# A change to a kernel

A Trainium2 kernel in Tile for eight cores. Each change is traced through the code before it is run; then its result is given, and at the end why.

## The inputs

From the reference program:

~~~python
kernel_name = 'mk_adaln_d1_jaxref_r4_33bfbf'
~~~

The reference program's inputs, by name, type and shape, before any split over the cores:

~~~text
L0_attn_x: bfloat16 [2, 2048, 512]
L0_attn_w_qkv: bfloat16 [1536, 512]
L0_attn_w_swiglu: bfloat16 [4096, 512]
L0_attn_w_out: bfloat16 [512, 2048]
L0_ffn_gate_w: bfloat16 [512, 8]
L0_ffn_w1: bfloat16 [8, 512, 256]
L0_ffn_b1: bfloat16 [8, 256]
L0_ffn_w2: bfloat16 [8, 256, 512]
L0_ffn_b2: bfloat16 [8, 512]
L0_ffn_shared_w1: bfloat16 [512, 512]
L0_ffn_shared_b1: bfloat16 [512]
L0_ffn_shared_w2: bfloat16 [512, 512]
L0_ffn_shared_b2: bfloat16 [512]
L0_c: bfloat16 [2, 512]
L0_wmod: bfloat16 [512, 3072]
~~~

## The kernel

This version passes the check below. Lines that stand in the diff are not repeated here, as marked.

~~~python
import numpy as np
import concourse.bass as bass
import concourse.tile as tile
from concourse import mybir
from concourse.masks import make_identity
from concourse.libnrt import PhysicalAddress, get_dma_mask_from_physical, logical_to_physical_core_id
from contextlib import ExitStack
BF = mybir.dt.bfloat16
F32 = mybir.dt.float32
AF = mybir.ActivationFunctionType
OP = mybir.AluOpType
EPS = 1.1920929e-07
GROUPS = [list(range(8))]
ALL = ("core_a", "core_b", "hbm")
def input_shard_spec():
    return {
        "L0_attn_x": ("core_a", ("core_b", "hbm"), None),
        "L0_attn_w_swiglu": (ALL, None),
        "L0_attn_w_out": (None, ALL),
        "L0_wmod": (None, ALL),
    }
def kernel(tc, ins, outs):
    nc = tc.nc
    out = outs[0]
    x = ins["L0_attn_x"][:]
    c = ins["L0_c"][:]
    w_qkv = ins["L0_attn_w_qkv"][:]
    w_sw = ins["L0_attn_w_swiglu"][:]
    w_out = ins["L0_attn_w_out"][:]
    wmod = ins["L0_wmod"][:]
    gate_w = ins["L0_ffn_gate_w"][:]
    w1 = ins["L0_ffn_w1"][:]
    b1 = ins["L0_ffn_b1"][:]
    w2 = ins["L0_ffn_w2"][:]
    b2 = ins["L0_ffn_b2"][:]
    sw1 = ins["L0_ffn_shared_w1"][:]
# ... lines 37 to 43 stand in the diff
        for r in range(8):
# ... lines 45 to 51 stand in the diff
        cp = st.enter_context(tc.tile_pool(name="const", bufs=1))
# ... lines 53 to 77 stand in the diff
        make_identity(nc, ident[:])
        ones = cp.tile([128, 128], BF, name="ones")
# ... lines 80 to 85 stand in the diff
        nc.gpsimd.affine_select(out=tri[:], in_=ones[:], compare_op=OP.is_ge, fill=0.0,
                                base=0, pattern=[[1, 128]], channel_multiplier=-1)
        identf = cp.tile([128, 128], F32, name="identf")
        warm = mm_tile(name="warm")
        def warm_pe(n):
            for _ in range(n):
                nc.tensor.matmul(warm[:], lhsT=zeros[:, 0:128], rhs=zeros[:], start=True, stop=True)
        def rsqrt(dst, src):
# ... lines 94 to 103 stand in the diff
        wsT = [cp.tile([128, 8, 4, 128], BF, name=f"wsT{i}", tag=f"A{i}") for i in range(4)]
        my_wo = [cp.tile([128, 512], BF, name=f"my_wo{j}") for j in range(2)]
        woT = [cp.tile([128, 8, 512], BF, name=f"woT{j}") for j in range(2)]
        mine = cp.tile([128, 8], F32, name="mine")
        every = cp.tile([128, 8, 8], F32, name="every")
        def ln_stats(mv, src):
            bs = wp.tile([128, 6], F32, name="bs", bufs=4)
            nc.vector.bn_stats(out=bs[:], in_=src)
            nc.vector.bn_aggr(out=mv, in_=bs[:])
        def ln_apply(dst_bf, src, mv, rs):
            nc.vector.tensor_scalar(out=dst_bf, in0=src, scalar1=mv[:, 0:1], scalar2=rs, op0=OP.subtract, op1=OP.mult)
        def layernorm_tile(src, dst_bf):
            mv = wp.tile([128, 2], F32, name="mv", bufs=4)
            ln_stats(mv[:], src)
            rs = wp.tile([128, 1], F32, name="rs", bufs=4)
            nc.vector.tensor_scalar(out=rs[:], in0=mv[:, 1:2], scalar1=1e-5, scalar2=None, op0=OP.add)
            rsqrt(rs[:], rs[:])
# ... lines 121 to 226 stand in the diff
        ssqs = cp.tile([128, 8], F32, name="ssqs")
        w_sb = cp.tile([128, 4, 512], BF, name="w_sb", tag="F")
        wv_sb = cp.tile([128, 4, 512], BF, name="wv_sb", tag="G")
        eq_sb = cp.tile([128, 4, 512], BF, name="eq_sb", tag="S")
# ... lines 231 to 280 stand in the diff
        qps = []
        def q_proj(t):
# ... lines 283 to 289 stand in the diff
            q_norm(t)
        def q_sigmoid(t):
            th = wp.tile([128, 512], F32, name="th", tag="f32t", bufs=3)
            nc.scalar.activation(th[:], qps[t][:], AF.Tanh, scale=qst[:, t:t + 1])
# ... lines 294 to 343 stand in the diff
        brow = cp.tile([20, 128], BF, name="brow")
# ... lines 345 to 353 stand in the diff
        def load_moe():
            for dst in (sws[0:1, 0, 0, 0:1], w1s[0:1, 0, 0, 0:1], w1s[0:1, 4, 0, 0:1], sws[0:1, 1, 0, 0:1], w2s[0:1, 0, 0, 0:1], w2s[0:1, 4, 0, 0:1]):
                nc.gpsimd.memset(dst, 0.0)
            nc.sync.dma_start(sws[:, 0, :, :], sw1.rearrange("(k p) h -> p k h", p=128))
            for e in range(0, 8, 4):
                nc.sync.dma_start(w1s[:, e:e + 4, :, :].rearrange("p e k h -> p (e k) h"), w1[e:e + 4].rearrange("e (k p) h -> p (e k) h", p=128))
            nc.sync.dma_start(sws[:, 1, :, :], sw2.rearrange("(k p) h -> p k h", p=128))
            for e in range(0, 8, 4):
                nc.sync.dma_start(w2s[:, e:e + 4, :, :].rearrange("p e k h -> p (e k) h"), w2[e:e + 4].rearrange("e (k p) h -> p (e k) h", p=128))
        yT = cp.tile([128, 4, 512], BF, name="yT", tag="E")
        crs = cp.tile([128, 8, 8], F32, name="crs")
        crb = cp.tile([128, 8], F32, name="crb")
        car = cp.tile([128, 4, 2, 4], F32, name="car")
        def carries():
            nc.vector.tensor_tensor(out=crs[:], in0=every[:], in1=ctab[:, 0:8].unsqueeze(2).to_broadcast([128, 8, 8]), op=OP.mult)
            nc.vector.tensor_reduce(out=crb[:], in_=crs[:].rearrange("p r f -> p f r"), axis=mybir.AxisListType.X, op=OP.add)
            nc.vector.tensor_tensor(out=car[:].rearrange("p t i b -> p t (i b)"), in0=pre[:].rearrange("p t i b -> p t (i b)"),
                                    in1=crb[:].unsqueeze(1).to_broadcast([128, 4, 8]), op=OP.add)
        def cum(src, t):
            ps = mm_tile((128, 4, 128), name="cum")
# ... lines 374 to 404 stand in the diff
            for i in range(4):
                gps = mm_tile((128, 4, 128), name="gps2")
                ups = mm_tile((128, 4, 128), name="ups")
                for g0, ps in ((4, gps), (0, ups)):
                    for r in range(4):
                        for k in range(4):
                            nc.tensor.matmul(ps[:, r, :], lhsT=wsT[i][:, g0 + r, k, :], rhs=yT[:, k, tok], start=(k == 0), stop=(k == 3))
                sg = wp.tile([128, 4, 128], BF, name="silu", tag="bft", bufs=4)
                nc.scalar.activation(sg[:], gps[:], AF.Silu)
# ... lines 414 to 448 stand in the diff
            nc.vector.tensor_scalar(out=dd[:, 0:1], in0=m8[:, 0:1], scalar1=m8[:, 1:2], scalar2=0.5, op0=OP.subtract, op1=OP.mult)
            nc.scalar.activation(dd[:, 0:1], dd[:, 0:1], AF.Tanh)
            nc.vector.tensor_scalar(out=dd[:, 1:2], in0=dd[:, 0:1], scalar1=-0.5, scalar2=0.5, op0=OP.mult, op1=OP.add)
            nc.vector.tensor_scalar(out=dd[:, 0:1], in0=dd[:, 0:1], scalar1=0.5, scalar2=0.5, op0=OP.mult, op1=OP.add)
            ga = wp.tile([128, 8], F32, name="gaa")
            nc.vector.tensor_scalar(out=ga[:], in0=ls[:], scalar1=m8[:, 0:1], scalar2=dd[:, 0:1], op0=OP.is_equal, op1=OP.mult)
            gb = wp.tile([128, 8], F32, name="gbb")
            nc.vector.tensor_scalar(out=gb[:], in0=ls[:], scalar1=m8[:, 1:2], scalar2=dd[:, 1:2], op0=OP.is_equal, op1=OP.mult)
            nc.vector.tensor_tensor(out=gates[:, t, 0:8], in0=ga[:], in1=gb[:], op=OP.add)
        def gate_transpose(t):
            tp = tp_tile("tpg")
            nc.tensor.transpose(tp[0:9, 0, :], gates[:, t, :], ident[:])
            nc.vector.tensor_copy(gT[0:9, t * 128:(t + 1) * 128], tp[0:9, 0, :])
            if t % 2:
                h = t // 2
                nc.sync.dma_start(gt_d[h], gT[0:8, h * 256:(h + 1) * 256])
                nc.sync.dma_start(gbc[h][:], gt_d[h].unsqueeze(0).to_broadcast([128, 8, 256]))
# ... lines 466 to 497 stand in the diff
        router(1)
        outproj(2)
        hs = cp.tile([128, 20, 512], BF, name="hs", tag="B")
# ... lines 501 to 508 stand in the diff
                        nc.tensor.matmul(ps[:, j, :], lhsT=sws[:, 0, k, (j0 + j) * 128:(j0 + j + 1) * 128], rhs=h2T[:, k, hh], start=(k == 0), stop=(k == 3))
                for j in range(2):
                    nc.scalar.activation(hs[:, 16 + j0 + j, hh], ps[:, j, :], AF.Gelu, bias=bcol[:, 16 + j0 + j:17 + j0 + j])
        def expert1(e, h):
            hh = slice(h * 256, (h + 1) * 256)
            ps = mm_tile((128, 2, 256), name="m1")
            for j in range(2):
                for k in range(4):
                    nc.tensor.matmul(ps[:, j, :], lhsT=w1s[:, e, k, j * 128:(j + 1) * 128], rhs=h2T[:, k, hh], start=(k == 0), stop=(k == 3))
            gl = wp.tile([128, 2, 256], BF, name="gl", bufs=6)
            for j in range(2):
                nc.scalar.activation(gl[:, j, :], ps[:, j, :], AF.Gelu, bias=bcol[:, e * 2 + j:e * 2 + j + 1])
            nc.vector.tensor_tensor(out=hs[:, e * 2:e * 2 + 2, hh], in0=gl[:], in1=gbc[h][:, e:e + 1, :].to_broadcast([128, 2, 256]), op=OP.mult)
        shared1(0)
        outproj(3)
        h2_transpose(2)
        for e in range(8):
            expert1(e, 0)
            if e == 2:
                router(2)
            if e == 3:
# ... lines 530 to 539 stand in the diff
        pieces = [(0, 0, 512), (1, 0, 512), (2, 0, 256), (2, 256, 512), (3, 0, 256), (3, 256, 512)]
        gat = [cp.tile([128, 7, c1 - c0], BF, name=f"gat{i}", tag=f"A{i}" if i < 4 else ("K2", "K1")[i - 4]) for i, (t, c0, c1) in enumerate(pieces)]
        ov = out[:, :, :].rearrange("b (r t p) d -> t p (b r) d", r=4, t=4)
        with tc.collective(replica_groups=GROUPS, shared_outs=[g[:] for g in gat], sems=len(pieces)) as cc:
            for t, c0, c1 in pieces:
                ps = mm_tile((128, c1 - c0), name="m2")
                tok = slice(t * 128, (t + 1) * 128)
                nc.tensor.matmul(ps[:], lhsT=gT[:, tok], rhs=b2s[:, c0:c1], start=True, stop=False)
                for j in range(4):
                    nc.tensor.matmul(ps[:], lhsT=hs[:, 16 + j, tok], rhs=sws[:, 1, j, c0:c1], start=False, stop=False)
                for e in range(8):
# ... lines 551 to 557 stand in the diff
                phys = [logical_to_physical_core_id(base + r, arm.node_id_4) for r in range(8)]
                rank = arm.logical % 8
                me = int(arm) % 128
                if rank == 0:
                    cc.wait_entry_barrier(synchronizes=[g[:] for g in gat])
                    total = sum(bin(get_dma_mask_from_physical(p, me)).count("1") for p in phys[1:])
                    for i, (t, c0, c1) in enumerate(pieces):
                        nc.sync.dma_start(ov[t, :, 0, c0:c1], yo[:, t, c0:c1])
                        cc.wait_inc(cc.sems[i], total, acquire=[gat[i][:]])
                        nc.sync.dma_start(ov[t, :, 1:8, c0:c1], gat[i][:])
                else:
                    root = PhysicalAddress.from_phys(phys[0], node_id=arm.node_id_4)
                    mask = get_dma_mask_from_physical(me, phys[0])
                    for i, (t, c0, c1) in enumerate(pieces):
                        cc.remote_dma(gat[i][:, rank - 1, :], yo[:, t, c0:c1], remote_sem=cc.sems[i],
                                      pid=root.pnc, routing_id=root.rid, dma_engine_mask=mask)
~~~

## The check

Each version is built for the chip and then run in the instruction-level simulator with its race detector on. The run must end, and the outputs must be finite and agree with the reference within bounds. A version can fail by a data race, a semaphore race, a deadlock, NaN or inf, wrong values, a read of memory that it has not written, or a refusal by the build. The simulator fills memory that was never written with NaN and refuses most reads of bytes that still belong to an earlier tile. Tile gives a tile its slot at its first write; tiles of one tag take their slots in the order in which the code first writes them, while other ready work may be reordered; a deadlock over slots is found when the kernel is built.

## Change 1, to the kernel above

~~~diff
--- before.py
+++ after.py
@@ -37,7 +37,6 @@
     sb1 = ins["L0_ffn_shared_b1"][:]
     sw2 = ins["L0_ffn_shared_w2"][:]
     sb2 = ins["L0_ffn_shared_b2"][:]
-    pid = nc.sync.partition_id()
     tab = np.zeros((8, 128, 9), np.float32)
     for p in range(8):
         tab[p, :, 8] = p // 4
@@ -45,7 +44,7 @@
             if r // 4 == p // 4 and r < p:
                 tab[p, :, r] = 1.0
     tab_d = nc.inline_tensor(tab, name="core_tab")
-    gb_d = nc.dram_tensor("gate_rows", [8, 128], F32)
+    gb_d = nc.dram_tensor("gate_rows", [16, 128], F32)
     gt_d = nc.dram_tensor("expert_gates", [2, 8, 256], BF)
     with ExitStack() as st:
         st.enter_context(tc.manual_schedule(engines={mybir.EngineType.PE, mybir.EngineType.Pool, mybir.EngineType.DVE, mybir.EngineType.Activation, mybir.EngineType.SP}))
@@ -53,25 +52,30 @@
         wp = st.enter_context(tc.tile_pool(name="work", bufs=2))
         pp = st.enter_context(tc.tile_pool(name="psum", bufs=2, space=bass.MemoryType.PSUM))
         def mm_tile(shape=(128, 512), name="mm"):
-            return pp.tile(list(shape), F32, name=name, tag="mm", bufs=6)
+            return pp.tile(list(shape), F32, name=name, tag="mm", bufs=5)
         def tp_tile(name="tp"):
-            return pp.tile([128, 8, 128], BF, name=name, tag="tp", bufs=2)
+            return pp.tile([128, 4, 128], BF, name=name, tag="tp", bufs=3)
+        def small_tile(shape, name):
+            full = pp.tile([128, 32], F32, name=name, tag="tp", bufs=3)
+            return full
+        xs = cp.tile([128, 4, 512], BF, name="xs")
+        wk_nat = cp.tile([128, 4, 512], BF, name="wk_nat", tag="G")
         crow = cp.tile([2, 512], BF, name="crow")
         nc.scalar.dma_start(crow[:], c)
-        qn_kv = cp.tile([128, 512], BF, name="qn_kv")
-        qn_q = cp.tile([64, 512], BF, name="qn_q")
-        wq_v = w_qkv.rearrange("(t r c) d -> t r c d", t=3, r=8)
+        nc.sync.dma_start(xs[:, 0, :], x[0, 0:128, :])
         wm = cp.tile([128, 4, 384], BF, name="wm")
         nc.scalar.dma_start(wm[:], wmod.rearrange("(k p) n -> p k n", p=128))
-        for t in (1, 2):
-            nc.sync.dma_start(qn_kv[(t - 1) * 64:t * 64, :], wq_v[t, bass.ds(pid, 1), :, :].rearrange("o c d -> (o c) d"))
-        xs = cp.tile([128, 4, 512], BF, name="xs")
-        nc.scalar.dma_start(xs[:, 0, :], x[0, 0:128, :])
+        nc.sync.dma_start(xs[:, 1, :], x[0, 128:256, :])
+        nc.sync.dma_start(wk_nat[:], w_qkv[512:1024, :].rearrange("(a p) d -> p a d", p=128))
+        pid = nc.sync.partition_id()
         ctab = cp.tile([128, 9], F32, name="ctab")
         nc.sync.dma_start(ctab[:], tab_d[bass.ds(pid, 1), :, :].rearrange("o a b -> (o a) b"))
-        for t in range(1, 4):
+        qn = cp.tile([128, 512], BF, name="qn")
+        wq_v = w_qkv.rearrange("(t r c) d -> t r c d", t=3, r=8)
+        for i, t in enumerate((2, 0)):
+            nc.sync.dma_start(qn[i * 64:(i + 1) * 64, :], wq_v[t, bass.ds(pid, 1), :, :].rearrange("o c d -> (o c) d"))
+        for t in range(2, 4):
             nc.sync.dma_start(xs[:, t, :], x[0, t * 128:(t + 1) * 128, :])
-        nc.sync.dma_start(qn_q[:], wq_v[0, bass.ds(pid, 1), :, :].rearrange("o c d -> (o c) d"))
         sw_nat = cp.tile([128, 4, 512], BF, name="sw_nat", tag="S")
         wo_nat = cp.tile([128, 4, 256], BF, name="wo_nat")
         ident = cp.tile([128, 128], BF, name="ident")
@@ -80,6 +84,8 @@
         nc.vector.memset(ones[:], 1.0)
         zeros = cp.tile([128, 512], BF, name="zeros")
         nc.vector.memset(zeros[:], 0.0)
+        onef = cp.tile([128, 1], F32, name="onef")
+        nc.vector.memset(onef[:], 1.0)
         mhalf = cp.tile([128, 1], F32, name="mhalf")
         nc.vector.memset(mhalf[:], -0.5)
         tri = cp.tile([128, 128], BF, name="tri")
@@ -94,10 +100,9 @@
             nc.gpsimd.tensor_tensor(out=dst, in0=src, in1=mhalf[:].to_broadcast([128, src.shape[1]]), op=OP.pow)
         mymod = cp.tile([128, 6], F32, name="mymod")
         everym = cp.tile([128, 8, 6], F32, name="everym")
-        my_k = cp.tile([128, 4, 64], BF, name="my_k")
         my_v = cp.tile([128, 4, 64], BF, name="my_v")
         my_q = cp.tile([128, 4, 64], BF, name="my_q")
-        wkT = cp.tile([128, 8, 4, 64], BF, name="wkT", tag="K0")
+        wkT = cp.tile([128, 4, 512], BF, name="wkT", tag="K0")
         wvT = cp.tile([128, 8, 4, 64], BF, name="wvT", tag="K1")
         wqT = cp.tile([128, 8, 4, 64], BF, name="wqT", tag="K2")
         my_ws = [cp.tile([128, 4, 128], BF, name=f"my_ws{i}") for i in range(4)]
@@ -121,106 +126,107 @@
             ln_apply(dst_bf, src, mv, rs[:])
         modc = cp.tile([128, 24], F32, name="modc")
         hT = cp.tile([128, 4, 512], BF, name="hT")
-        def transpose_mod(xn, t, ln, dstT, eng):
+        def x_transpose(xn):
             tp = tp_tile("tpx")
             for d in range(4):
                 nc.tensor.transpose(tp[:, d, :], xn[:, d * 128:(d + 1) * 128], ident[:])
+            return tp
+        def modulate(tp, t, ln, dstT, on_act):
             sh, scl = 12 * ln, 12 * ln + 4
             for d in range(4):
                 dst = dstT[:, d, t * 128:(t + 1) * 128]
-                if eng == 0:
+                if d in on_act:
+                    nc.scalar.activation(dst, tp[:, d, :], AF.Identity,
+                                         scale=modc[:, scl + d:scl + d + 1], bias=modc[:, sh + d:sh + d + 1])
+                else:
                     nc.vector.tensor_scalar(out=dst, in0=tp[:, d, :], scalar1=modc[:, scl + d:scl + d + 1],
                                             scalar2=modc[:, sh + d:sh + d + 1], op0=OP.mult, op1=OP.add)
-                else:
-                    nc.scalar.activation(dst, tp[:, d, :], AF.Identity,
-                                         scale=modc[:, scl + d:scl + d + 1], bias=modc[:, sh + d:sh + d + 1])
         cs = ExitStack()
-        cc = cs.enter_context(tc.collective(replica_groups=GROUPS, shared_outs=[everym[:], wkT[:], wvT[:], wqT[:], *[w[:] for w in wsT], *[w[:] for w in woT], every[:]], sems=11))
+        cc = cs.enter_context(tc.collective(replica_groups=GROUPS, shared_outs=[everym[:], wvT[:], wqT[:], *[w[:] for w in wsT], *[w[:] for w in woT], every[:]], sems=10))
         sems = list(cc.sems)
         def send(dst, src, pat):
             s = sems.pop(0)
             inc = cc.remote_dma_broadcast_einops(dst, src, remote_sem=s, repeat=pat)
             cc.wait_inc(s, inc, acquire=[dst])
-        cps = mm_tile((128, 8), "cps")
+        cps = small_tile((128, 8), "cps")
         warm_pe(2)
         for k in range(4):
             nc.tensor.matmul(cps[:, 2 * k:2 * k + 2], lhsT=crow[:, k * 128:(k + 1) * 128], rhs=ident[0:2, 0:2], start=True, stop=True)
         ce = cp.tile([128, 8], F32, name="ce")
-        nc.scalar.activation(ce[:], cps[:], AF.Exp, scale=-1.0)
+        nc.scalar.activation(ce[:], cps[:, 0:8], AF.Exp, scale=-1.0)
         nc.vector.tensor_scalar(out=ce[:], in0=ce[:], scalar1=1.0, scalar2=None, op0=OP.add)
         nc.vector.reciprocal(ce[:], ce[:])
         sc = cp.tile([128, 4, 2], BF, name="sc")
-        nc.vector.tensor_tensor(out=sc[:].rearrange("p a b -> p (a b)"), in0=cps[:], in1=ce[:], op=OP.mult)
-        mps = mm_tile((128, 3, 2), "mps")
-        warm_pe(3)
+        nc.vector.tensor_tensor(out=sc[:].rearrange("p a b -> p (a b)"), in0=cps[:, 0:8], in1=ce[:], op=OP.mult)
+        mps = small_tile((128, 6), "mps")
+        warm_pe(2)
         for i in range(3):
             for k in range(4):
-                nc.tensor.matmul(mps[:, i, :], lhsT=wm[:, k, i * 128:(i + 1) * 128], rhs=sc[:, k, :], start=(k == 0), stop=(k == 3))
-        nc.scalar.activation(mymod[:].rearrange("p (b i) -> p i b", i=3), mps[:], AF.Copy)
-        send(everym[:], mymod[:], "R p f -> S p R f")
-        warm_pe(1)
+                nc.tensor.matmul(mps[:, 2 * i:2 * i + 2], lhsT=wm[:, k, i * 128:(i + 1) * 128], rhs=sc[:, k, :], start=(k == 0), stop=(k == 3))
         mv1 = cp.tile([128, 4, 2], F32, name="mv1")
         rs1 = cp.tile([128, 4], F32, name="rs1")
+        bs0 = wp.tile([128, 6], F32, name="bs", bufs=4)
+        nc.vector.bn_stats(out=bs0[:], in_=xs[:, 0, :])
+        nc.vector.tensor_copy(mymod[:, 0:3], mps[:, 0:6:2])
+        nc.vector.tensor_tensor(out=mymod[:, 3:6], in0=mps[:, 1:6:2], in1=mymod[:, 0:3], op=OP.subtract)
+        nc.vector.bn_aggr(out=mv1[:, 0, :], in_=bs0[:])
+        nc.vector.tensor_scalar(out=rs1[:, 0:1], in0=mv1[:, 0:1, 1], scalar1=1e-5, scalar2=None, op0=OP.add)
+        send(everym[:], mymod[:], "R p f -> S p R f")
+        rsqrt(rs1[:, 0:1], rs1[:, 0:1])
+        warm_pe(3)
         xns = []
         def ln1_stats(t0, t1):
             for t in range(t0, t1):
                 ln_stats(mv1[:, t, :], xs[:, t, :])
             nc.vector.tensor_scalar(out=rs1[:, t0:t1], in0=mv1[:, t0:t1, 1], scalar1=1e-5, scalar2=None, op0=OP.add)
         def ln1_apply(t):
-            xn = wp.tile([128, 512], BF, name="xn", bufs=4)
+            xn = wp.tile([128, 512], BF, name="xn", bufs=6)
             ln_apply(xn[:], xs[:, t, :], mv1[:, t, :], rs1[:, t:t + 1])
             xns.append(xn)
         def send_w(dst, src):
             send(dst[:].rearrange("p r k c -> p r (k c)"), src[:].rearrange("p k c -> p (k c)"), "R p f -> S p R f")
-        tp = tp_tile("tpk")
-        for d in range(4):
-            nc.tensor.transpose(tp[:, d, :], qn_kv[:, d * 128:(d + 1) * 128], ident[:])
-        ln1_stats(0, 1)
-        nc.vector.tensor_copy(my_k[:], tp[:, 0:4, 0:64])
-        send_w(wkT, my_k)
-        rsqrt(rs1[:, 0:1], rs1[:, 0:1])
-        nc.vector.tensor_copy(my_v[:], tp[:, 0:4, 64:128])
-        send_w(wvT, my_v)
-        warm_pe(3)
+        hsq = cp.tile([128, 4, 512], BF, name="hsq", tag="E")
+        def h_sq(t):
+            tok = slice(t * 128, (t + 1) * 128)
+            nc.gpsimd.tensor_tensor(out=hsq[:, :, tok], in0=hT[:, :, tok], in1=hT[:, :, tok], op=OP.mult)
+        def ws_transpose(i, eng):
+            tp = tp_tile("tps")
+            for d in range(4):
+                nc.tensor.transpose(tp[:, d, :], sw_nat[:, i, d * 128:(d + 1) * 128], ident[:])
+            if eng == 0:
+                nc.vector.tensor_copy(my_ws[i][:], tp[:])
+            else:
+                nc.scalar.activation(my_ws[i][:], tp[:], AF.Copy)
+        ln1_apply(0)
+        ln1_stats(1, 2)
+        rsqrt(rs1[:, 1:2], rs1[:, 1:2])
+        tx0 = x_transpose(xns[0])
+        for a in range(0, 4, 2):
+            kp = pp.tile([128, 2, 4, 128], BF, name="kp", tag="mm", bufs=5)
+            for b in range(2):
+                for d in range(4):
+                    nc.tensor.transpose(kp[:, b, d, :], wk_nat[:, a + b, d * 128:(d + 1) * 128], ident[:])
+            nc.scalar.activation(wkT[:, :, a * 128:(a + 1) * 128], kp[:, 0], AF.Copy)
+            nc.vector.tensor_copy(wkT[:, :, (a + 1) * 128:(a + 2) * 128], kp[:, 1])
+        ln1_apply(1)
+        tx1 = x_transpose(xns[1])
         tp = tp_tile("tpq")
         for d in range(4):
-            nc.tensor.transpose(tp[:, d, 0:64], qn_q[:, d * 128:(d + 1) * 128], ident[0:64, 0:64])
-        nc.scalar.activation(my_q[:], tp[:, 0:4, 0:64], AF.Copy, scale=-1.0)
-        warm_pe(1)
-        ln1_stats(1, 2)
-        ln1_apply(0)
-        rsqrt(rs1[:, 1:2], rs1[:, 1:2])
-        send_w(wqT, my_q)
-        for dst in (sw_nat[0:1, 0, 0:1], wo_nat[0:1, 0, 0:1]):
-            nc.gpsimd.memset(dst, 0.0)
-        nc.sync.dma_start(sw_nat[:], w_sw.rearrange("(a p) d -> p a d", p=128))
-        nc.sync.dma_start(wo_nat[:], w_out.rearrange("(a p) f -> p a f", p=128))
-        mdif = cp.tile([128, 24], F32, name="mdif")
-        mdv = mdif[:].rearrange("p (r i) -> p r i", i=3)
-        nc.vector.tensor_tensor(out=mdv, in0=everym[:, :, 3:6], in1=everym[:, :, 0:3], op=OP.subtract)
-        nc.vector.scalar_tensor_tensor(out=modc[:].rearrange("p (r i) -> p r i", i=3), in0=mdv, scalar=ctab[:, 8:9],
+            nc.tensor.transpose(tp[:, d, :], qn[:, d * 128:(d + 1) * 128], ident[:])
+        nc.vector.scalar_tensor_tensor(out=modc[:].rearrange("p (r i) -> p r i", i=3), in0=everym[:, :, 3:6], scalar=ctab[:, 8:9],
                                        in1=everym[:, :, 0:3], op0=OP.mult, op1=OP.add)
         mod2 = modc[:].rearrange("p (l a) -> p l a", l=2)
         nc.vector.tensor_scalar(out=mod2[:, :, 4:8], in0=mod2[:, :, 4:8], scalar1=1.0, scalar2=None, op0=OP.add)
-        hsq = cp.tile([128, 4, 512], BF, name="hsq", tag="E")
-        def h_sq(t):
-            tok = slice(t * 128, (t + 1) * 128)
-            nc.vector.tensor_tensor(out=hsq[:, :, tok], in0=hT[:, :, tok], in1=hT[:, :, tok], op=OP.mult)
-        def ws_transpose(i):
-            tp = tp_tile("tps")
-            for d in range(4):
-                nc.tensor.transpose(tp[:, d, :], sw_nat[:, i, d * 128:(d + 1) * 128], ident[:])
-            nc.vector.tensor_copy(my_ws[i][:], tp[:, 0:4, :])
-        ln1_apply(1)
-        transpose_mod(xns[0], 0, 0, hT, 0)
-        transpose_mod(xns[1], 1, 0, hT, 1)
-        warm_pe(1)
+        nc.scalar.activation(my_v[:], tp[:, :, 0:64], AF.Copy)
+        send_w(wvT, my_v)
+        modulate(tx0, 0, 0, hT, (2, 3))
         h_sq(0)
-        ln1_stats(2, 3)
-        rsqrt(rs1[:, 2:3], rs1[:, 2:3])
-        ln1_stats(3, 4)
-        rsqrt(rs1[:, 3:4], rs1[:, 3:4])
-        ln1_apply(2)
+        nc.scalar.activation(my_q[:], tp[:, :, 64:128], AF.Copy, scale=-1.0)
+        nc.gpsimd.memset(sw_nat[0:1, 0, 0:1], 0.0)
+        nc.sync.dma_start(sw_nat[:], w_sw.rearrange("(a p) d -> p a d", p=128))
+        send_w(wqT, my_q)
+        modulate(tx1, 1, 0, hT, (2, 3))
+        h_sq(1)
         epsq = cp.tile([128, 4], F32, name="epsq")
         kst = cp.tile([128, 4, 2], F32, name="kst")
         qst = cp.tile([128, 4], F32, name="qst")
@@ -231,50 +237,70 @@
         def proj(part, t):
             ps = mm_tile(name="qkv")
             for d in range(4):
-                rhs = (wqT, wkT, wvT)[part][:, :, d, :]
-                nc.tensor.matmul(ps[:].rearrange("p (a b) -> p a b", a=8), lhsT=hT[:, d, t * 128:(t + 1) * 128], rhs=rhs,
-                                 start=(d == 0), stop=(d == 3))
+                if part == 1:
+                    nc.tensor.matmul(ps[:], lhsT=hT[:, d, t * 128:(t + 1) * 128], rhs=wkT[:, d, :], start=(d == 0), stop=(d == 3))
+                else:
+                    nc.tensor.matmul(ps[:].rearrange("p (a b) -> p a b", a=8), lhsT=hT[:, d, t * 128:(t + 1) * 128],
+                                     rhs=(wqT if part == 0 else wvT)[:, :, d, :], start=(d == 0), stop=(d == 3))
             return ps
         def sum_sq(ps, idx):
             junk = wp.tile([128, 512], BF, name="junk", tag="bft", bufs=4)
             nc.scalar.activation(junk[:], ps[:], AF.Square, scale=512.0 ** -0.5, accum_out=ssqs[:, idx:idx + 1])
         kps = []
-        msp = mm_tile((128, 4), "msp")
         def k_exp(t):
             nc.scalar.activation(w_sb[:, t, :], kps[t][:], AF.Exp, scale=kst[:, t, 1:2])
         def k_mm(t):
             kps.append(proj(1, t))
+        def k_ms(t):
+            msp = small_tile((128, 1), "msp")
+            for d in range(4):
+                nc.tensor.matmul(msp[:, 0:1], lhsT=hsq[:, d, t * 128:(t + 1) * 128], rhs=ones[:, 0:1], start=(d == 0), stop=(d == 3))
+            sum_sq(kps[t], t)
+            nc.vector.tensor_scalar(out=kst[:, t, 0:1], in0=msp[:, 0:1], scalar1=1.0 / 512, scalar2=EPS, op0=OP.mult, op1=OP.add)
+            nc.vector.tensor_scalar(out=epsq[:, t:t + 1], in0=kst[:, t, 0:1], scalar1=EPS, scalar2=None, op0=OP.mult)
         def k_st(t):
-            for d in range(4):
-                nc.tensor.matmul(msp[:, t:t + 1], lhsT=hsq[:, d, t * 128:(t + 1) * 128], rhs=ones[:, 0:1], start=(d == 0), stop=(d == 3))
-            nc.vector.tensor_scalar(out=kst[:, t, 0:1], in0=msp[:, t:t + 1], scalar1=1.0 / 512, scalar2=EPS, op0=OP.mult, op1=OP.add)
-            nc.vector.tensor_scalar(out=epsq[:, t:t + 1], in0=kst[:, t, 0:1], scalar1=EPS, scalar2=None, op0=OP.mult)
-            sum_sq(kps[t], t)
             nc.vector.tensor_tensor(out=kst[:, t, 1:2], in0=ssqs[:, t:t + 1], in1=epsq[:, t:t + 1], op=OP.add)
             rsqrt(kst[:, t, :], kst[:, t, :])
+        def v_proj(t):
+            ps = proj(2, t)
+            nc.vector.scalar_tensor_tensor(out=wv_sb[:, t, :], in0=ps[:], scalar=kst[:, t, 0:1], in1=w_sb[:, t, :], op0=OP.mult, op1=OP.mult)
         k_mm(0)
-        h_sq(1)
-        transpose_mod(xns[2], 2, 0, hT, 0)
+        ln1_stats(2, 3)
+        rsqrt(rs1[:, 2:3], rs1[:, 2:3])
+        k_ms(0)
+        ln1_apply(2)
+        k_st(0)
         k_mm(1)
-        ln1_apply(3)
-        k_st(0)
+        tx2 = x_transpose(xns[2])
+        k_ms(1)
+        modulate(tx2, 2, 0, hT, (2, 3))
         h_sq(2)
-        transpose_mod(xns[3], 3, 0, hT, 0)
-        k_mm(2)
+        ln1_stats(3, 4)
+        rsqrt(rs1[:, 3:4], rs1[:, 3:4])
         k_st(1)
         k_exp(0)
+        k_mm(2)
+        ln1_apply(3)
+        k_ms(2)
+        tx3 = x_transpose(xns[3])
+        modulate(tx3, 3, 0, hT, (2, 3))
         h_sq(3)
-        ws_transpose(0)
-        send_w(wsT[0], my_ws[0])
-        k_mm(3)
         k_st(2)
         k_exp(1)
-        ws_transpose(1)
+        k_mm(3)
+        k_ms(3)
+        ws_transpose(0, 1)
+        send_w(wsT[0], my_ws[0])
+        k_exp(2)
+        k_st(3)
+        v_proj(0)
+        ws_transpose(1, 1)
         send_w(wsT[1], my_ws[1])
-        k_st(3)
-        k_exp(2)
+        v_proj(1)
         k_exp(3)
-        tot = mm_tile((128, 2, 4, 4), "tot")
+        v_proj(2)
+        v_proj(3)
+        tot = small_tile((128, 2, 4, 4), "tot")[:].rearrange("p (i b t) -> p i b t", i=2, b=4)
         def totals(i, src, t):
             for b in range(4):
                 nc.tensor.matmul(tot[:, i, b, t:t + 1], lhsT=src[:, t, b * 128:(b + 1) * 128], rhs=ones[:, 0:1], start=True, stop=True)
@@ -283,7 +309,9 @@
             qps.append(proj(0, t))
         def q_norm(t):
             sum_sq(qps[t], 4 + t)
-            nc.vector.tensor_scalar(out=qst[:, t:t + 1], in0=ssqs[:, 4 + t:5 + t], scalar1=epsq[:, t:t + 1], scalar2=4.0 if t else 1.0, op0=OP.add, op1=OP.mult)
+            q_scale(t)
+        def q_scale(t):
+            nc.vector.tensor_scalar(out=qst[:, t:t + 1], in0=ssqs[:, 4 + t:5 + t], scalar1=epsq[:, t:t + 1], scalar2=1.0 if t < 2 else 4.0, op0=OP.add, op1=OP.mult)
             rsqrt(qst[:, t:t + 1], qst[:, t:t + 1])
         def q_stats(t):
             q_proj(t)
@@ -294,50 +322,35 @@
             nc.gpsimd.tensor_scalar(out=eq_sb[:, t, :], in0=th[:], scalar1=-0.5, scalar2=0.5, op0=OP.mult, op1=OP.add)
         def q_exp(t):
             nc.scalar.activation(eq_sb[:, t, :], qps[t][:], AF.Exp, scale=qst[:, t:t + 1])
-        gB = cp.tile([128, 2, 512], F32, name="gB")
-        gcol = cp.tile([128, 2, 4], F32, name="gcol")
-        gabs = cp.tile([128, 2, 4], F32, name="gabs")
-        grow = cp.tile([8, 128], F32, name="grow")
-        gsrc = mod2[:, :, 8:12]
-        nc.vector.scalar_tensor_tensor(out=gabs[:], in0=gsrc, scalar=-1.0, in1=gsrc, op0=OP.mult, op1=OP.max)
-        nc.vector.tensor_scalar(out=gabs[:], in0=gabs[:], scalar1=0.25, scalar2=2.0, op0=OP.max, op1=OP.mult)
-        nc.vector.tensor_scalar(out=gcol[:], in0=gsrc, scalar1=0.0, scalar2=0.5, op0=OP.is_ge, op1=OP.subtract)
-        nc.vector.tensor_tensor(out=gcol[:], in0=gcol[:], in1=gabs[:], op=OP.mult)
-        nc.vector.tensor_copy(identf[:], ident[:])
         for t in range(4):
-            ps = proj(2, t)
-            nc.vector.scalar_tensor_tensor(out=wv_sb[:, t, :], in0=ps[:], scalar=kst[:, t, 0:1], in1=w_sb[:, t, :], op0=OP.mult, op1=OP.mult)
-            if t < 2:
-                ws_transpose(t + 2)
-                if t == 0:
-                    send_w(wsT[2], my_ws[2])
+            totals(0, w_sb, t)
         q_proj(0)
-        gps = mm_tile((8, 128), "gps")
-        nc.tensor.matmul(gps[:], lhsT=gcol[:].rearrange("p a b -> p (a b)"), rhs=identf[:], start=True, stop=True)
-        nc.vector.tensor_copy(grow[:], gps[:])
-        nc.sync.dma_start(gb_d[:, :], grow[:])
-        nc.sync.dma_start(gB[:].rearrange("p l (a b) -> p (l a) b", a=4), gb_d[:, :].unsqueeze(0).to_broadcast([128, 8, 128]))
-        for i, src in ((0, w_sb), (1, wv_sb)):
-            for t in range(4):
-                totals(i, src, t)
-        nc.vector.tensor_reduce(out=mine[:], in_=tot[:].rearrange("p i b t -> p (i b) t"), axis=mybir.AxisListType.X, op=OP.add)
+        for t in range(4):
+            totals(1, wv_sb, t)
+        mine_in = tot.rearrange("p i b t -> p (i b) t")
+        nc.vector.tensor_reduce(out=mine[:], in_=mine_in, axis=mybir.AxisListType.X, op=OP.add)
         send(every[:], mine[:], "R p f -> S p R f")
         q_norm(0)
-        send_w(wsT[3], my_ws[3])
         q_exp(0)
         q_proj(1)
         tots = cp.tile([128, 2, 4, 4], F32, name="tots")
-        nc.vector.tensor_copy(tots[:], tot[:])
+        nc.vector.tensor_copy(tots[:], tot)
         pre = cp.tile([128, 4, 2, 4], F32, name="pre")
         nc.vector.memset(pre[:, 0], 0.0)
         nc.vector.memset(pre[:, 0, 0], 1e-6)
         for t in range(3):
             nc.vector.tensor_tensor(out=pre[:, t + 1], in0=pre[:, t], in1=tots[:, :, :, t], op=OP.add)
+        ws_transpose(2, 0)
+        send_w(wsT[2], my_ws[2])
+        q_norm(1)
+        q_exp(1)
+        nc.gpsimd.memset(wo_nat[0:1, 0, 0:1], 0.0)
+        nc.sync.dma_start(wo_nat[:], w_out.rearrange("(a p) f -> p a f", p=128))
         def wo_transpose(j):
             tp = tp_tile("tpo")
             for d in range(4):
                 nc.tensor.transpose(tp[:, d, :], wo_nat[:, d, j * 128:(j + 1) * 128], ident[:])
-            nc.scalar.activation(my_wo[j][:].rearrange("p (a b) -> p a b", a=4), tp[:, 0:4, :], AF.Copy)
+            nc.scalar.activation(my_wo[j][:].rearrange("p (a b) -> p a b", a=4), tp[:], AF.Copy)
             send(woT[j][:], my_wo[j][:], "R p f -> S p R f")
         gw = cp.tile([128, 4, 8], BF, name="gw")
         nc.sync.dma_start(gw[:], gate_w.rearrange("(k p) e -> p k e", p=128))
@@ -345,9 +358,6 @@
         nc.sync.dma_start(brow[0:16, :], b1.rearrange("e (a b) -> (e a) b", a=2))
         nc.sync.dma_start(brow[16:20, :], sb1.rearrange("(a b) -> a b", a=4))
         b2s = cp.tile([128, 512], BF, name="b2s")
-        nc.gpsimd.memset(b2s[:], 0.0)
-        nc.sync.dma_start(b2s[0:8, :], b2)
-        nc.sync.dma_start(b2s[8:9, :], sb2.rearrange("(o d) -> o d", o=1))
         sws = cp.tile([128, 2, 4, 512], BF, name="sws")
         w1s = cp.tile([128, 8, 4, 256], BF, name="w1s")
         w2s = cp.tile([128, 8, 2, 512], BF, name="w2s")
@@ -374,31 +384,36 @@
             for b in range(4):
                 nc.tensor.matmul(ps[:, b, :], lhsT=src[:, t, b * 128:(b + 1) * 128], rhs=tri[:], start=True, stop=True)
             return ps
-        dens = [None] * 4
+        dens = {}
         def new_den(t):
-            dens[t] = wp.tile([128, 4, 128], F32, name="dens", bufs=2)
+            dens[t] = [wp.tile([128, 2, 128], F32, name="dens", bufs=4) for _ in range(2)]
+        def den(t, b):
+            return dens[t][b // 2][:, b % 2, :]
         def eq_transpose(t):
             tp = tp_tile("tpe")
             for b in range(4):
                 nc.tensor.transpose(tp[:, b, :], eq_sb[:, t, b * 128:(b + 1) * 128], ident[:])
             return tp
         def y_den(ps, t, b):
-            nc.vector.scalar_tensor_tensor(out=dens[t][:, b, :], in0=ps[:, b, :], scalar=car[:, t, 0, b:b + 1], in1=dens[t][:, b, :], op0=OP.add, op1=OP.mult)
+            nc.vector.scalar_tensor_tensor(out=den(t, b), in0=ps[:, b, :], scalar=car[:, t, 0, b:b + 1], in1=den(t, b), op0=OP.add, op1=OP.mult)
+        def y_inv(t, h):
+            nc.scalar.activation(dens[t][h][:], dens[t][h][:], AF.Abs_reciprocal_sqrt)
+            nc.scalar.activation(dens[t][h][:], dens[t][h][:], AF.Square)
         def y_num(ps, t, b, out):
-            nc.vector.scalar_tensor_tensor(out=out, in0=ps[:, b, :], scalar=car[:, t, 1, b:b + 1], in1=dens[t][:, b, :], op0=OP.add, op1=OP.mult)
+            nc.vector.scalar_tensor_tensor(out=out, in0=ps[:, b, :], scalar=car[:, t, 1, b:b + 1], in1=den(t, b), op0=OP.add, op1=OP.mult)
         late = {}
         def y_piece(tb):
             t, b = tb
             if b == 0:
                 cw, cv = cum(w_sb, t), cum(wv_sb, t)
                 new_den(t)
+                for bb in range(4):
+                    nc.scalar.activation(den(t, bb), cw[:, bb, :], AF.Identity, bias=car[:, t, 0, bb:bb + 1])
                 late[t] = cv, eq_transpose(t)
-                for bb in range(4):
-                    nc.scalar.activation(dens[t][:, bb, :], cw[:, bb, :], AF.Identity, bias=car[:, t, 0, bb:bb + 1])
-            nc.vector.reciprocal(dens[t][:, b, :], dens[t][:, b, :])
-            y_num(late[t][0], t, b, dens[t][:, b, :])
-            if b == 3:
-                nc.vector.tensor_tensor(out=yT[:, :, t * 128:(t + 1) * 128], in0=dens[t][:], in1=late[t][1][:, 0:4, :], op=OP.mult)
+            nc.vector.reciprocal(den(t, b), den(t, b))
+            y_num(late[t][0], t, b, den(t, b))
+            if b % 2:
+                nc.vector.tensor_tensor(out=yT[:, b - 1:b + 1, t * 128:(t + 1) * 128], in0=dens[t][b // 2][:], in1=late[t][1][:, b - 1:b + 1, :], op=OP.mult)
         act = cp.tile([128, 16, 512], BF, name="act", tag="B")
         def swiglu(t, hooks={}):
             tok = slice(t * 128, (t + 1) * 128)
@@ -414,35 +429,66 @@
                 nc.vector.tensor_tensor(out=act[:, i:16:4, tok], in0=ups[:], in1=sg[:], op=OP.mult)
                 for fn, a in hooks.get(i, ()):
                     fn(a)
-        x2 = cp.tile([128, 4, 512], F32, name="x2", tag="H")
+        x2 = cp.tile([128, 4, 512], F32, name="x2")
         h2T = cp.tile([128, 4, 512], BF, name="h2T", tag="F")
         gates = cp.tile([128, 4, 9], BF, name="gates")
         gT = cp.tile([128, 512], BF, name="gT")
-        nc.gpsimd.memset(gT[:], 0.0)
         gbc = [cp.tile([128, 8, 256], BF, name=f"gbc{h}", tag=f"K{h}") for h in range(2)]
         nc.vector.memset(gates[:], 1.0)
         xn2 = [None] * 4
         def outproj(t):
             ps = mm_tile(name="ops")
             tok = slice(t * 128, (t + 1) * 128)
-            for d in range(4):
-                nc.tensor.matmul(ps[:, d * 128:(d + 1) * 128], lhsT=hT[:, d, tok], rhs=ident[:], start=(d == 0), stop=False)
             for f in range(16):
-                nc.tensor.matmul(ps[:], lhsT=act[:, f, tok], rhs=woT[f % 2][:, f // 2, :], start=False, stop=(f == 15))
-            nc.vector.tensor_tensor(out=x2[:, t, :], in0=ps[:], in1=gB[:, 0, :], op=OP.mult)
-            nc.vector.tensor_tensor(out=x2[:, t, :], in0=x2[:, t, :], in1=xs[:, t, :], op=OP.add)
-            xn = wp.tile([128, 512], BF, name="xn", bufs=4)
+                nc.tensor.matmul(ps[:], lhsT=act[:, f, tok], rhs=woT[f % 2][:, f // 2, :], start=(f == 0), stop=(f == 15))
+            tm = wp.tile([128, 512], F32, name="tm", tag="f32t", bufs=3)
+            nc.vector.tensor_tensor(out=tm[:], in0=ps[:], in1=gB[:, 0:4, :].rearrange("p a b -> p (a b)"), op=OP.mult)
+            nc.vector.tensor_tensor(out=x2[:, t, :], in0=tm[:], in1=x2[:, t, :], op=OP.add)
+            xn = wp.tile([128, 512], BF, name="xn", bufs=6)
             layernorm_tile(x2[:, t, :], xn[:])
             xn2[t] = xn
+        gB = cp.tile([128, 16, 128], F32, name="gB")
+        gcol = cp.tile([128, 4, 4], F32, name="gcol")
+        gabs = cp.tile([128, 2, 4], F32, name="gabs")
+        grow = cp.tile([16, 128], F32, name="grow")
+        def gate_rows(_):
+            nc.vector.tensor_copy(identf[:], ident[:])
+            gsrc = mod2[:, :, 8:12]
+            nc.vector.scalar_tensor_tensor(out=gabs[:], in0=gsrc, scalar=-1.0, in1=gsrc, op0=OP.mult, op1=OP.max)
+            nc.vector.tensor_scalar(out=gabs[:], in0=gabs[:], scalar1=0.25, scalar2=2.0, op0=OP.max, op1=OP.mult)
+            nc.vector.tensor_scalar(out=gcol[:, 0:2, :], in0=gsrc, scalar1=0.0, scalar2=0.5, op0=OP.is_ge, op1=OP.subtract)
+            nc.vector.tensor_tensor(out=gcol[:, 0:2, :], in0=gcol[:, 0:2, :], in1=gabs[:], op=OP.mult)
+            nc.vector.tensor_tensor(out=gcol[:, 2, :], in0=gcol[:, 0, :], in1=modc[:, 4:8], op=OP.mult)
+            nc.vector.tensor_tensor(out=gcol[:, 3, :], in0=gcol[:, 0, :], in1=modc[:, 0:4], op=OP.mult)
+        def gate_spread(_):
+            gps = mm_tile((16, 128), "gps")
+            nc.tensor.matmul(gps[:], lhsT=gcol[:].rearrange("p a b -> p (a b)"), rhs=identf[:], start=True, stop=True)
+            nc.vector.tensor_copy(grow[:], gps[:])
+            nc.sync.dma_start(gb_d[:, :], grow[:])
+            nc.sync.dma_start(gB[:], gb_d[:, :].unsqueeze(0).to_broadcast([128, 16, 128]))
+        def residual(t):
+            g = gB[:].rearrange("p (l a) b -> p l (a b)", l=4)
+            nc.gpsimd.tensor_tensor(out=x2[:, t, :], in0=xns[t][:], in1=g[:, 2, :], op=OP.mult)
+            nc.gpsimd.tensor_tensor(out=x2[:, t, :], in0=x2[:, t, :], in1=g[:, 3, :], op=OP.add)
+            nc.gpsimd.tensor_tensor(out=x2[:, t, :], in0=x2[:, t, :], in1=xs[:, t, :], op=OP.add)
+        bcol = cp.tile([128, 20], F32, name="bcol")
+        def bias_cols(_):
+            bps = tp_tile("bps")
+            nc.tensor.transpose(bps[:, 0, 0:20], brow[:], ident[0:20, 0:20])
+            nc.vector.tensor_copy(bcol[:], bps[:, 0, 0:20])
+            for dst in (b2s, gT):
+                nc.gpsimd.memset(dst[:], 0.0)
+            nc.sync.dma_start(b2s[0:8, :], b2)
+            nc.sync.dma_start(b2s[8:9, :], sb2.rearrange("(o d) -> o d", o=1))
         def h2_transpose(t):
-            transpose_mod(xn2[t], t, 1, h2T, 1)
+            modulate(x_transpose(xn2[t]), t, 1, h2T, range(4) if t < 3 else ())
         def router(t):
             tok = slice(t * 128, (t + 1) * 128)
-            lg = mm_tile((128, 8), "lg")
+            lg = small_tile((128, 8), "lg")
             for d in range(4):
-                nc.tensor.matmul(lg[:], lhsT=h2T[:, d, tok], rhs=gw[:, d, :], start=(d == 0), stop=(d == 3))
+                nc.tensor.matmul(lg[:, 0:8], lhsT=h2T[:, d, tok], rhs=gw[:, d, :], start=(d == 0), stop=(d == 3))
             ls = wp.tile([128, 8], F32, name="ls")
-            nc.vector.tensor_copy(ls[:], lg[:])
+            nc.vector.tensor_copy(ls[:], lg[:, 0:8])
             m8 = wp.tile([128, 8], F32, name="m8")
             nc.vector.max(out=m8[:], in_=ls[:])
             dd = wp.tile([128, 2], F32, name="dd")
@@ -466,32 +512,47 @@
         cw, cv = cum(w_sb, 0), cum(wv_sb, 0)
         new_den(0)
         tp = eq_transpose(0)
-        nc.vector.tensor_scalar(out=dens[0][:], in0=tp[:, 0:4, :], scalar1=1.0, scalar2=None, op0=OP.add)
-        q_norm(1)
+        for h in range(2):
+            nc.vector.tensor_scalar(out=dens[0][h][:], in0=tp[:, 2 * h:2 * h + 2, :], scalar1=1.0, scalar2=None, op0=OP.add)
+        cw1, cv1 = cum(w_sb, 1), cum(wv_sb, 1)
         q_proj(2)
+        tp = eq_transpose(1)
+        new_den(1)
+        for h in range(2):
+            nc.scalar.activation(dens[1][h][:], tp[:, 2 * h:2 * h + 2, :], AF.Identity, bias=onef[:])
+        ajunk = cp.tile([128, 1], F32, name="ajunk")
+        nc.scalar.activation(ajunk[:], onef[:], AF.Abs_reciprocal_sqrt)
+        sum_sq(qps[2], 6)
         q_proj(3)
+        ws_transpose(3, 1)
+        send_w(wsT[3], my_ws[3])
         carries()
+        for h in range(2):
+            for b in (2 * h, 2 * h + 1):
+                y_den(cw, 0, b)
+            y_inv(0, h)
+        for h in range(2):
+            for b in (2 * h, 2 * h + 1):
+                y_den(cw1, 1, b)
+            y_inv(1, h)
+            for b in (2 * h, 2 * h + 1):
+                y_num(cv, 0, b, yT[:, b, 0:128])
         for b in range(4):
-            y_den(cw, 0, b)
-        nc.scalar.activation(dens[0][:], dens[0][:], AF.Abs_reciprocal_sqrt)
-        nc.scalar.activation(dens[0][:], dens[0][:], AF.Square)
-        for b in range(4):
-            y_num(cv, 0, b, yT[:, b, 0:128])
-        def q_late(t):
-            if t > 1:
-                q_norm(t)
-            q_sigmoid(t)
-        bps = tp_tile("bps")
-        nc.tensor.transpose(bps[:, 0, 0:20], brow[:], ident[0:20, 0:20])
-        bcol = cp.tile([128, 20], F32, name="bcol")
-        nc.vector.tensor_copy(bcol[:], bps[:, 0, 0:20])
+            y_num(cv1, 1, b, yT[:, b, 128:256])
+        q_scale(2)
+        q_norm(3)
+        nc.scalar.activation(ajunk[:], onef[:], AF.Silu)
+        q_sigmoid(2)
+        q_sigmoid(3)
         yp = lambda t, *bs: [(y_piece, (t, b)) for b in bs]
-        swiglu(0, {0: [(q_late, 1), (q_late, 2)], 1: [*yp(1, 0, 1), (wo_transpose, 0)], 2: [*yp(1, 2, 3), (wo_transpose, 1)], 3: [(q_late, 3)]})
+        swiglu(0, {0: [(gate_rows, 0), (gate_spread, 0)], 1: [*yp(2, 0, 1), (wo_transpose, 0)], 2: [*yp(2, 2, 3), (wo_transpose, 1)], 3: [(bias_cols, 0)]})
         cs.close()
         load_moe()
-        swiglu(1, {i: yp(2, i) for i in range(4)})
+        for t in range(4):
+            residual(t)
+        swiglu(1, {i: yp(3, i) for i in range(4)})
         outproj(0)
-        swiglu(2, {0: yp(3, 0), 1: yp(3, 1), 2: [(h2_transpose, 0), *yp(3, 2)], 3: yp(3, 3)})
+        swiglu(2, {2: [(h2_transpose, 0)]})
         router(0)
         outproj(1)
         swiglu(3, {0: [(gate_transpose, 0)], 2: [(h2_transpose, 1)]})
@@ -501,8 +562,9 @@
         def shared1(h):
             hh = slice(h * 256, (h + 1) * 256)
             for j0 in range(0, 4, 2):
-                if h == 0 and j0 == 2:
-                    gate_transpose(1)
+                if j0 == 2:
+                    for t in ((1,), (2, 3))[h]:
+                        gate_transpose(t)
                 ps = mm_tile((128, 2, 256), name="m1")
                 for j in range(2):
                     for k in range(4):
@@ -530,10 +592,7 @@
                 h2_transpose(3)
             if e == 6:
                 router(3)
-            if e == 7:
-                gate_transpose(2)
         shared1(1)
-        gate_transpose(3)
         for e in range(8):
             expert1(e, 1)
         yo = cp.tile([128, 4, 512], BF, name="yo", tag="G")
@@ -551,7 +610,7 @@
                     for j in range(2):
                         nc.tensor.matmul(ps[:], lhsT=hs[:, e * 2 + j, tok], rhs=w2s[:, e, j, c0:c1], start=False, stop=(e == 7 and j == 1))
                 tm = wp.tile([128, c1 - c0], F32, name="tm", tag="f32t", bufs=3)
-                nc.vector.tensor_tensor(out=tm[:], in0=ps[:], in1=gB[:, 1, c0:c1], op=OP.mult)
+                nc.vector.tensor_tensor(out=tm[:], in0=ps[:], in1=gB[:, 4:8, :].rearrange("p a b -> p (a b)")[:, c0:c1], op=OP.mult)
                 nc.vector.tensor_tensor(out=yo[:, t, c0:c1], in0=tm[:], in1=x2[:, t, c0:c1], op=OP.add)
             for arm in tc.SwitchCoreId([mybir.EngineType.Pool, mybir.EngineType.SP]):
                 base = arm.logical - arm.logical % 8
~~~

### Trace

1. Hunks in order.
 - `pid` moves later on SP; `gb_d` grows from 8 to 16 rows.
 - PSUM: tag `mm` goes 6 to 5 slots, tag `tp` 2 to 3, with `small_tile` ([128,32] F32) under `tp`. New loads: `wk_nat` (tag `G`) and `qn`; `qn_kv` and `qn_q` go.
 - `onef` is added, `my_k` goes, and `wkT` becomes [128,4,512] (tag `K0`).
 - `transpose_mod` splits into `x_transpose` and `modulate`. The collective goes from 11 to 10 semaphores. `cps`, `mps`, `msp` and `tot` become small tiles. Each core transposes K itself. `ws_transpose` gains an engine choice, and its calls move.
 - The K/V loop is reordered through `k_mm`, `k_ms`, `k_st`, `v_proj`.
 - Q part: `q_scale`; `ws_transpose(2, 0)` now follows `q_proj(1)`; the `wo_nat` load moves.
 - `dens` is halved into two tiles; `y_inv` is added.
 - `outproj` loses its `hT` term; `residual`, `gate_rows`, `gate_spread` and `bias_cols` are added; `x2` loses tag `H`.
 - Before `swiglu(0)`: two `cum` pairs, `ws_transpose(3, 1)` after `q_proj(3)`, and `y_den`/`y_num` for t = 0 and 1.
 - `gate_transpose` calls move into `shared1`; `gB` indices change in the output stage.

2. Semaphores. The remaining sends are `everym`, `wvT`, `wqT`, four `wsT`, two `woT` and `every`: 1+2+4+2+1 = 10. `sems=10` and `sems.pop(0)` agree, and `wkT` is out of `shared_outs` and is no longer sent.

3. Modulation values. `mps` column 2i+b holds chunk i for batch b. `mymod[:, 0:3]` takes columns 0, 2, 4. `mymod[:, 3:6]` takes 1, 3, 5 minus the former, one PSUM operand and one SBUF operand. Then `modc` = difference × `ctab[:, 8:9]` + base, the same value as the removed `mdif` form. Each `mps` accumulation group finishes before the next start flag, so clearing the bank's written-bits loses nothing.

4. K weights. `wk_nat[p, a, :]` is row 512+128a+p. For a=0 the trip fills `kp[:, 0]` and `kp[:, 1]`, copied to `wkT` columns 0:128 and 128:256; a=2 fills 256:384 and 384:512. `kp` is 2·4·128·2 = 2048 B, one bank. ScalarE and VectorE both read that bank. The Trainium skill on PSUM says two engines in one bank and quadrant collide, reads included; Tile orders same-bank pairs of two engines within a tensor, so this closes.

5. `qn` has V in rows 0:64 and Q in rows 64:128, from `enumerate((2, 0))`. After the transposes, `tp[:, :, 0:64]` goes to `my_v` and `tp[:, :, 64:128]`, negated, to `my_q`. This matches.

6. PSUM slots. Before `q_proj(3)`, live `mm` tiles are `cw`, `cv`, `cw1`, `cv1`, `qps[2]`: five of five. Does `q_proj(3)` block for ever? It waits for `cw`, whose readers are the four `y_den(cw, 0, b)` on VectorE. Those need `carries()`, `dens[0]` and `every`, none of which depends on `q_proj(3)`; the second half's `y_den` writes a separate `dens` tile, so it does not wait for `y_inv(0, 0)` on ScalarE. Taken alone, this wait ends.

7. SBUF tags with one slot in `cp` (`bufs=1`).
 - `G`: `wk_nat`, then `wv_sb`. The last read of `wk_nat` is in the `kp` loop, ahead of `v_proj(0)`.
 - `E`: `hsq`, last read in `k_ms(3)`, then `yT`, first written by `y_num(cv, 0, ...)`. This closes.
 - `K0`: `wkT`, last read in `k_mm(3)`, well before `gbc[0]`.
 - `S`: `sw_nat = cp.tile(..., tag="S")` and `eq_sb = cp.tile([128, 4, 512], BF, name="eq_sb", tag="S")`, both unaltered. Is `sw_nat` finished before `eq_sb` is first written?

8. Accesses under `S`.
 - `sw_nat` is first written by the Pool memset and the load, then read by `ws_transpose(i, eng)` for i = 0, 1, 2, 3, through `nc.tensor.transpose(tp[:, d, :], sw_nat[:, i, ...], ident[:])`.
 - `eq_sb` is first written by `q_exp(0)`: `nc.scalar.activation(eq_sb[:, t, :], qps[t][:], AF.Exp, ...)`.
 - In the old order, `ws_transpose(t + 2)` for t = 0 and 1 stood in the V loop, before `q_proj(0)` and `q_exp(0)`: all four reads came first.
 - In the new order, `ws_transpose(0, 1)` and `(1, 1)` precede; then come `q_norm(0)`, `q_exp(0)`, `q_proj(1)`, `ws_transpose(2, 0)`, `q_exp(1)`, the `cum` calls, `eq_transpose(0)`, `q_proj(2)`, `eq_transpose(1)`, `q_proj(3)` and only then `ws_transpose(3, 1)`.

9. Follow the slot. `eq_sb` needs the single `S` slot, released only after every accessor of `sw_nat`, so `q_exp(0)` waits for the transposes of `ws_transpose(3, 1)`. On TensorE those stand behind `eq_transpose(0)`, which reads `eq_sb[:, 0, ...]` written by `q_exp(0)`. The ring is: `q_exp(0)` → release of `sw_nat` → `ws_transpose(3, 1)` → `eq_transpose(0)` → `q_exp(0)`.

10. Could reordering open the ring? `manual_schedule` names PE, and PE is handed the code's order. Even under free order, `tpe` from `eq_transpose(0)` and `tps` from `ws_transpose(3, 1)` both carry tag `tp`, whose tiles are first written in code order; `tps` cannot be written before `tpe`, and `tpe` is written only from `eq_sb`. `ws_transpose(2, 0)` alone might proceed, but the fourth read cannot. No core's data or timing enters.

11. Remaining places. `q_scale` uses 1.0 for t < 2, matching `q_exp(0)` and `q_exp(1)`, and 4.0 for t = 2, 3, matching Tanh of half the argument. For t = 0 and 1, `dens` becomes (1+exp)·(sum+carry), and Abs_reciprocal_sqrt then Square gives the inverse. `dens` has four slots: t = 0 and 1 fill them, and t = 2 waits for the `y_num` reads at t = 0.

12. `xn` has six slots: `xns` takes four, `outproj(0)` and `outproj(1)` two more, and `outproj(2)` reuses that of `xns[0]` after `residual(0)`. `residual` runs on GpSimd with SBUF operands only, as the Trainium skill on GPSIMD bars PSUM. `x2[:, t, :]` is written there before `outproj(t)` reads it. `gcol` rows 2 and 3 are gate × scale and gate × shift, replacing the removed `hT` product.

13. Weighing. The values, semaphores and PSUM slots above close. The `S` ring is certain on every schedule and is met while slots are assigned, before anything runs. The forecast is a deadlock reported by the build: `eq_sb` waits for `sw_nat`, whose last reader stands behind a reader of `eq_sb`.

Verdict before the run: it deadlocks (chance of passing: 4 in 100).

### Result

The version deadlocked.

~~~text
concourse.bass_interp.DeadlockException: Deadlock detected!
Tile eq_sb_283 (needed by I-471, InstActivation from kernel.py::324) is waiting for a slot of tag 'S' of pool 'const' (bufs=1); all of that tag's slots are held by sw_nat_123.
If the tiles on a line above must be live at the same time, raise bufs= for their tag or give some of them another tag.
Core 0, ins I-494, InstActivation from kernel.py::248 deadlocked waiting for instruction I-471, InstActivation from kernel.py::324 to start in instruction I-494
Core 0, ins I-495, InstTensorScalarPtr from kernel.py::314 deadlocked waiting for instruction I-494, InstActivation from kernel.py::248 to complete in instruction I-495
Core 0, ins I-496, InstTensorTensor from kernel.py::100 deadlocked waiting for instruction I-495, InstTensorScalarPtr from kernel.py::314 to complete in instruction I-496
Core 0, ins I-497, InstActivation from kernel.py::324 deadlocked waiting for instruction I-496, InstTensorTensor from kernel.py::100 to complete in instruction I-497
Core 0, ins I-497, InstActivation from kernel.py::324 deadlocked waiting for instruction I-494, InstActivation from kernel.py::248 to start in instruction I-497
Core 0, ins I-498, InstMemset from kernel.py::347 deadlocked waiting for instruction I-496, InstTensorTensor from kernel.py::100 to start in instruction I-498
Core 0, ins I-499, InstDMACopy from kernel.py::348 deadlocked waiting for instruction I-498, InstMemset from kernel.py::347 to complete in instruction I-499
Core 0, ins I-501, InstDMACopy from kernel.py::356 deadlocked waiting for instruction I-499, InstDMACopy from kernel.py::348 to start in instruction I-501
Core 0, ins I-503, InstDMACopy from kernel.py::358 deadlocked waiting for instruction I-501, InstDMACopy from kernel.py::356 to start in instruction I-503
Core 0, ins I-504, InstDMACopy from kernel.py::359 deadlocked waiting for instruction I-503, Ins
~~~

## Trying a fix

Steps 8 and 9 found it: I-471 at kernel.py::324 is `q_exp(0)`, and `eq_sb_283` lacks slot `S`, held by `sw_nat_123`. The repair must separate them. `K0` suits: `wkT` ends at `k_mm(3)`, `gbc[0]` starts in `gate_transpose(1)`, and all three take 4096 bytes.

~~~diff
--- before.py
+++ after.py
@@ -234,5 +234,5 @@
         w_sb = cp.tile([128, 4, 512], BF, name="w_sb", tag="F")
         wv_sb = cp.tile([128, 4, 512], BF, name="wv_sb", tag="G")
-        eq_sb = cp.tile([128, 4, 512], BF, name="eq_sb", tag="S")
+        eq_sb = cp.tile([128, 4, 512], BF, name="eq_sb", tag="K0")
         def proj(part, t):
             ps = mm_tile(name="qkv")
~~~

`q_exp(0)` now waits only for readers of `wkT`, all earlier, and `gbc[0]` waits for `eq_transpose(3)` in `swiglu(1)`, also earlier, so the ring opens and no byte is added. The five `mm` and three `tp` slots close on a recount. The remaining risk is a fault hidden by the first: the changed kernel fills SBUF nearly to its usable 208 KiB, and its later instructions have not yet run. Chance of passing: 83 in 100.

The patched version passed the check.

The pass confirms the ring through `S` and bears out the space and PSUM counts; the patched version was not run on a chip. The patch cures the fault and keeps the order of change 1: `k_mm(3)` already precedes `q_proj(0)` on TensorE, and `q_exp(0)` needs `qps[0]` in any case. "waits only for readers of `wkT`" is too narrow, since `q_exp(0)` also waits for `qps[0]` and `qst`. Moving `ws_transpose(3, 1)` before `q_exp(0)` would cut the ring but take back that move.

## Why change 1 failed

By the rules of the check and of Tile, a tile of a single-slot tag can be written first only when every reader of the tile that holds the slot has finished, so no such reader may depend on the new tile's contents. Before the change, `ws_transpose(t + 2)` sat in the V loop, so all four reads of `sw_nat` preceded `q_exp(0)`; the tag lines themselves did not change.

On a chip. The build stops while the instructions are being ordered, so no program exists and nothing reaches a chip.

The trace in hindsight. The decision came in steps 8 and 9: the move of `ws_transpose(3, 1)` past `eq_transpose(0)`, then the ring through the single `S` slot.

Step 8's list is inexact in one place: only the `cum` calls for t = 0 stand before `eq_transpose(0)`, and the pair for t = 1 follows it; the ring does not turn on this. The counts of 10 semaphores, 2048 B for `kp`, five `mm` slots and four `dens` slots come out the same again.

Step 10's "PE is handed the code's order" is a guess about `manual_schedule`; its `tp` argument carries the step without it. The first run stopped in the build and left steps 11 and 12 open. The patched version ran through that code and passed, so no second fault was hidden behind the ring.

To carry over. When a change moves a reader of a tile later, check every tile sharing its single-slot tag: if the next tile's first write must precede something that this reader then stands behind, whether by data, by an engine's kept order or by the first-write order of a shared tag, the slot never frees.
